# A change to a kernel

A Trainium2 kernel in Tile for eight cores. Each change is traced through the code before it is run; then its result is given, and at the end why.

## The inputs

From the reference program:

~~~python
kernel_name = 'mk_seq_preln_d1_jaxref_r8_0c9815'
~~~

The reference program's inputs, by name, type and shape, before any split over the cores:

~~~text
L0_attn_x: bfloat16 [1, 2048, 256]
L0_attn_Wq: bfloat16 [256, 256]
L0_attn_Wk: bfloat16 [64, 256]
L0_attn_Wv: bfloat16 [64, 256]
L0_attn_Wp: bfloat16 [256, 256]
L0_ffn_gate_w: bfloat16 [16, 256]
L0_ffn_w_gate_up: bfloat16 [16, 256, 352]
L0_ffn_w_down: bfloat16 [16, 176, 256]
L0_ffn_shared_gate_up: bfloat16 [256, 704]
L0_ffn_shared_down: bfloat16 [352, 256]
~~~

## The kernel

This version passes the check below.

~~~python
import numpy as np
import concourse.bass as bass
from concourse import mybir
BF = mybir.dt.bfloat16
F32 = mybir.dt.float32
U32 = mybir.dt.uint32
AF = mybir.ActivationFunctionType
OP = mybir.AluOpType
NC = 8
T = 64
EPS = 1e-5
RATE = [(0, 0), (0, 1), (1, 1), (1, 1)]
def input_shard_spec():
    return {}
def _np_bf16():
    import ml_dtypes
    return ml_dtypes.bfloat16
def _tables():
    half = 8
    inv = 1.0 / 10000.0 ** (np.arange(half) / half)
    tab = np.zeros((NC, 128, 1040), np.float64)
    def rope(tok):
        ang = tok[None, :] * inv[np.arange(16) % 8][:, None]
        return np.cos(ang), np.sin(ang)
    for c in range(NC):
        kt = 256 * c + np.arange(256)
        qt = 8 * np.arange(256) + c
        for o, tok in ((0, kt), (512, qt)):
            cs, sn = rope(tok)
            for h in range(4):
                tab[c, 32 * h : 32 * h + 16, o : o + 256] = cs
                tab[c, 32 * h : 32 * h + 16, o + 256 : o + 512] = sn
        tab[c, :, 1024:1040] = np.arange(128)[:, None] <= (8 * np.arange(16) + c)[None, :]
    return tab.astype(_np_bf16())
def _consts():
    ident = np.eye(128)
    rot = np.zeros((128, 128))
    sel = np.zeros((128, 128))
    for h in range(4):
        for d in range(8):
            rot[32 * h + d + 8, 32 * h + d] = -1.0
            rot[32 * h + d, 32 * h + d + 8] = 1.0
        sel[32 * h + 16, 32 * h : 32 * h + 32] = 1.0
    ones_row = np.zeros((128, 1))
    ones_row[16::32] = 1.0
    iota = np.tile(np.arange(16)[None, :], (128, 1))
    return np.concatenate([ident, rot, sel, ones_row, iota, np.zeros((128, 15))], 1).astype(_np_bf16())
def _units(ci):
    ga, gb = 4 * ci, 4 * ci + 4
    sizes = [(j, 16 * (gb - j)) for j in range(ga, gb)]
    full = [(j, 64) for j in range(ga)]
    units = []
    units.append([sizes[0], sizes[1], sizes[3]])
    rest = [sizes[2]]
    for i in range(0, len(full), 2):
        units.append(full[i : i + 2])
    units.insert(1, rest)
    out = []
    for u in units:
        o, lst = 0, []
        for j, n in u:
            lst.append((j, n, o))
            o += n
        out.append(lst)
    return out
def kernel(tc, ins, outs):
    nc = tc.nc
    x = ins["L0_attn_x"]
    out = outs[0]
    groups = [list(range(NC))]
    tab_d = nc.inline_tensor(_tables(), name="ropetab")
    con_d = nc.inline_tensor(_consts(), name="consts")
    from contextlib import ExitStack
    with ExitStack() as es:
        sb = es.enter_context(tc.sbuf_pool(name="sb", bufs=1))
        wk = es.enter_context(tc.sbuf_pool(name="wk", bufs=2))
        ptp = es.enter_context(tc.sbuf_pool(name="ptp", bufs=3))
        ps_s = es.enter_context(tc.psum_pool(name="ps_s", bufs=2))
        ps_a = es.enter_context(tc.psum_pool(name="ps_a", bufs=1))
        ps_f = es.enter_context(tc.psum_pool(name="ps_f", bufs=2))
        ps_y = es.enter_context(tc.psum_pool(name="ps_y", bufs=1))
        xf = x[0, :, :]
        pid_s = nc.sync.partition_id()
        pid_a = nc.scalar.partition_id()
        x_kv = sb.tile([128, 2, 256], BF, name="x_kv")
        nc.sync.dma_start(
            out=x_kv[:],
            in_=xf.rearrange("(c a p) d -> c p a d", c=8, a=2)[bass.ds(pid_s, 1)].rearrange("c p a d -> (c p) a d"),
        )
        wkp = sb.tile([128, 256], BF, name="wkp")
        nc.vector.memset(wkp[:], 0.0)
        wqp = sb.tile([128, 4, 256], BF, name="wqp")
        nc.vector.memset(wqp[:], 0.0)
        con = sb.tile([128, 416], BF, name="con")
        nc.gpsimd.dma_start(out=con[:], in_=con_d[:, :])
        wv = sb.tile([64, 256], BF, name="wv")
        tab = sb.tile([128, 1040], BF, name="tab")
        nc.scalar.dma_start(out=tab[:], in_=tab_d[bass.ds(pid_a, 1)].rearrange("c p f -> (c p) f"))
        for h in range(4):
            (nc.gpsimd if h % 2 else nc.scalar).dma_start(
                out=wkp[32 * h : 32 * h + 16, :], in_=ins["L0_attn_Wk"][16 * h : 16 * h + 16, :]
            )
        nc.gpsimd.dma_start(out=wv[:], in_=ins["L0_attn_Wv"][:, :])
        x_q = sb.tile([128, 2, 256], BF, name="x_q")
        nc.sync.dma_start(
            out=x_q[:],
            in_=xf.rearrange("(a r c) d -> c r a d", a=2, c=8)[bass.ds(pid_s, 1)].rearrange("c r a d -> (c r) a d"),
        )
        for h in range(4):
            nc.sync.dma_start(
                out=wqp[32 * h : 32 * h + 16, :, :],
                in_=ins["L0_attn_Wq"][64 * h : 64 * h + 64, :].rearrange("(g d) c -> d g c", d=16),
            )
        wp = sb.tile([128, 2, 256], BF, name="wp")
        nc.sync.dma_start(out=wp[:], in_=ins["L0_attn_Wp"].rearrange("(a p) c -> p a c", p=128))
        gw = sb.tile([16, 256], BF, name="gw")
        nc.sync.dma_start(out=gw[:], in_=ins["L0_ffn_gate_w"][:, :])
        xr = sb.tile([128, 4, 256], BF, name="xr")
        for hf in range(2):
            nc.sync.dma_start(
                out=xr[64 * hf : 64 * hf + 64, :, :],
                in_=xf.rearrange("(a r c) d -> c r a d", a=4, c=8)[bass.ds(pid_s, 1)].rearrange(
                    "c r a d -> (c r) a d"
                ),
            )
        ident, irot = con[:, 0:128], con[:, 0:256]
        onesp = con[:, 384:385]
        iota16 = con[:, 385:401]
        mhalf = sb.tile([128, 1], F32, name="mhalf")
        nc.gpsimd.memset(mhalf[:], -0.5)
        pay = sb.tile([128, 400], BF, name="pay")
        nc.gpsimd.memset(pay[:, 256:400], 1.0)
        def layernorm(xin, rows, xn_out):
            st = wk.tile([128, 6], F32, name="st")
            mv = wk.tile([128, 2], F32, name="mv")
            nc.vector.bn_stats(out=st[:rows], in_=xin)
            nc.vector.bn_aggr(out=mv[:rows], in_=st[:rows])
            nc.vector.tensor_scalar(
                out=mv[:rows, 1:2], in0=mv[:rows, 1:2], scalar1=EPS, scalar2=1.0, op0=OP.add, op1=OP.mult
            )
            rs = wk.tile([128, 1], F32, name="rs")
            nc.gpsimd.tensor_tensor(out=rs[:rows], in0=mv[:rows, 1:2], in1=mhalf[:rows], op=OP.pow)
            nc.vector.tensor_scalar(
                out=xn_out, in0=xin, scalar1=mv[:rows, 0:1], scalar2=rs[:rows], op0=OP.subtract, op1=OP.mult
            )
        wkA = sb.tile([128, 2, 256], BF, name="wkA")
        wvT = sb.tile([128, 2, 64], BF, name="wvT")
        pwk = ps_s.tile([128, 2, 512], F32, name="pwk", tag="S")
        for k in range(2):
            nc.tensor.matmul(
                pwk[:, 0, 256 * k : 256 * k + 256],
                lhsT=wkp[:, 128 * k : 128 * k + 128],
                rhs=irot,
                start=True,
                stop=True,
                skip_group_check=True,
            )
        for k in range(2):
            nc.tensor.matmul(
                pwk[:, 1, 64 * k : 64 * k + 64],
                lhsT=wv[:, 128 * k : 128 * k + 128],
                rhs=ident[0:64, 0:64],
                start=True,
                stop=True,
                skip_group_check=True,
            )
        nc.scalar.copy(out=wkA[:].rearrange("p k f -> p (k f)"), in_=pwk[:, 0, :])
        nc.scalar.copy(out=wvT[:].rearrange("p k f -> p (k f)"), in_=pwk[:, 1, 0:128])
        xkn = sb.tile([128, 2, 256], BF, name="xkn")
        for a in range(2):
            layernorm(x_kv[:, a, :], 128, xkn[:, a, :])
        xkT = sb.tile([128, 2, 256], BF, name="xkT")
        px = ps_f.tile([128, 2, 256], BF, name="px", tag="F")
        for a in range(2):
            for k in range(2):
                nc.tensor.transpose(
                    out=px[:, k, 128 * a : 128 * a + 128], in_=xkn[:, a, 128 * k : 128 * k + 128], identity=ident
                )
        nc.scalar.copy(out=xkT[:], in_=px[:])
        pkv = ps_s.tile([128, 2, 512], F32, name="pkv", tag="S")
        for r in range(2):
            for k in range(2):
                nc.tensor.matmul(
                    pkv[:, 0, 256 * r : 256 * r + 256],
                    lhsT=wkA[:, k, 128 * r : 128 * r + 128],
                    rhs=xkT[:, k, :],
                    start=k == 0,
                    stop=k == 1,
                    skip_group_check=True,
                )
        for a in range(2):
            for k in range(2):
                nc.tensor.matmul(
                    pkv[:, 1, 64 * a : 64 * a + 64],
                    lhsT=xkT[:, k, 128 * a : 128 * a + 128],
                    rhs=wvT[:, k, :],
                    start=k == 0,
                    stop=k == 1,
                    skip_group_check=True,
                )
        kc = sb.tile([128, 2, 256], F32, name="kc")
        nc.vector.tensor_tensor(
            out=kc[:].rearrange("p r f -> p (r f)"), in0=pkv[:, 0, :], in1=tab[:, 0:512], op=OP.mult
        )
        nc.vector.scalar_tensor_tensor(
            out=pay[:, 0:256], in0=kc[:, 0, :], scalar=onesp, in1=kc[:, 1, :], op0=OP.add, op1=OP.add
        )
        nc.scalar.copy(
            out=pay[:, 256:392].rearrange("p (a h d) -> p a h d", a=2, h=4)[:, :, :, 0:16],
            in_=pkv[:, 1, 0:128].rearrange("p (a h d) -> p a h d", a=2, h=4),
        )
        every = sb.tile([128, 8, 400], BF, name="every")
        with tc.collective(replica_groups=groups, shared_outs=[every[:]], sems=1) as cc:
            (recv,) = cc.sems
            inc = cc.remote_dma_broadcast_einops(every[:], pay[:], remote_sem=recv, repeat="R p f -> S p R f")
            cc.wait_inc(recv, inc, acquire=[every[:]])
        wqA = sb.tile([128, 2, 4, 256], BF, name="wqA")
        for k in range(2):
            pwq = ps_s.tile([128, 2, 512], F32, name="pwq", tag="S")
            for g in range(4):
                nc.tensor.matmul(
                    pwq[:, g // 2, 256 * (g % 2) : 256 * (g % 2) + 256],
                    lhsT=wqp[:, g, 128 * k : 128 * k + 128],
                    rhs=irot,
                    start=True,
                    stop=True,
                    skip_group_check=True,
                )
            d = wqA[:, k].rearrange("p g f -> p (g f)").rearrange("p (b f) -> p b f", b=2)
            if k == 0:
                nc.scalar.copy(out=d, in_=pwq[:])
            else:
                nc.vector.tensor_copy(out=d, in_=pwq[:])
        xqn = sb.tile([128, 2, 256], BF, name="xqn")
        for a in range(2):
            layernorm(x_q[:, a, :], 128, xqn[:, a, :])
        xqT = sb.tile([128, 2, 256], BF, name="xqT")
        pxq = ps_f.tile([128, 2, 256], BF, name="pxq", tag="F")
        for a in range(2):
            for k in range(2):
                nc.tensor.transpose(
                    out=pxq[:, k, 128 * a : 128 * a + 128], in_=xqn[:, a, 128 * k : 128 * k + 128], identity=ident
                )
        nc.scalar.copy(out=xqT[:], in_=pxq[:])
        qT = sb.tile([128, 4, 256], BF, name="qT")
        for a in range(2):
            asl = slice(128 * a, 128 * a + 128)
            pq = ps_s.tile([128, 2, 512], F32, name="pq", tag="S")
            for r in range(2):
                for g in range(4):
                    for k in range(2):
                        nc.tensor.matmul(
                            pq[:, r, 128 * g : 128 * g + 128],
                            lhsT=wqA[:, k, g, 128 * r : 128 * r + 128],
                            rhs=xqT[:, k, asl],
                            start=k == 0,
                            stop=k == 1,
                            skip_group_check=True,
                        )
            qq = wk.tile([128, 2, 4, 128], F32, name="qq")
            for r in range(2):
                tb = tab[:, 512 + 256 * r + 128 * a : 512 + 256 * r + 128 * a + 128]
                nc.vector.tensor_tensor(
                    out=qq[:, r],
                    in0=pq[:, r, :].rearrange("p (g t) -> p g t", g=4),
                    in1=tb.unsqueeze(1).broadcast_to([128, 4, 128]),
                    op=OP.mult,
                )
            nc.gpsimd.tensor_tensor(out=qT[:, :, asl], in0=qq[:, 0], in1=qq[:, 1], op=OP.add)
        wpp = sb.tile([128, 2, 4, 4, 16], BF, name="wpp")
        for a in range(2):
            nc.gpsimd.tensor_copy(
                out=wpp[:, a].rearrange("p g h d -> p h g d"),
                in_=wp[:, a, :].rearrange("p (h g d) -> p h g d", h=4, g=4),
            )
        pw3 = ps_f.tile([128, 2, 256], BF, name="pw3", tag="F")
        for b in range(2):
            for a in range(2):
                nc.tensor.transpose(
                    out=pw3[:, b, 128 * a : 128 * a + 128],
                    in_=wpp[:, a].rearrange("p g h d -> p (g h d)")[:, 128 * b : 128 * b + 128],
                    identity=ident,
                )
        wpT = sb.tile([128, 2, 256], BF, name="wpT")
        nc.vector.tensor_copy(out=wpT[:], in_=pw3[:])
        pw4 = ps_f.tile([128, 2, 16], BF, name="pw4", tag="F")
        for k in range(2):
            nc.tensor.transpose(out=pw4[:, k, :], in_=gw[:, 128 * k : 128 * k + 128], identity=ident[0:16, 0:16])
        gwT = sb.tile([128, 2, 16], BF, name="gwT")
        nc.vector.tensor_copy(out=gwT[:], in_=pw4[:])
        wgu = sb.tile([128, 2, 16, 352], BF, name="wgu")
        sgu = sb.tile([128, 2, 704], BF, name="sgu")
        wd = sb.tile([128, 2, 13, 256], BF, name="wd")
        tok = every[0:1, 7, 0:1]
        for t in (wgu[0:1, 0, 0, 0:1], sgu[0:1, 0, 0:1], wd[0:1, 0, 0, 0:1]):
            nc.gpsimd.tensor_copy(out=t, in_=tok)
        wgv = ins["L0_ffn_w_gate_up"].rearrange("e (k p) j -> k p e j", k=2)
        for q in range(2):
            for hf in range(2):
                for k in range(2):
                    nc.sync.dma_start(
                        out=wgu[:, k, 8 * hf + 4 * q : 8 * hf + 4 * q + 4, :],
                        in_=wgv[k, :, 8 * hf + 4 * q : 8 * hf + 4 * q + 4, :],
                    )
        nc.sync.dma_start(out=sgu[:], in_=ins["L0_ffn_shared_gate_up"].rearrange("(k p) j -> p k j", k=2))
        wdn = ins["L0_ffn_w_down"].rearrange("e j h -> (e j) h").rearrange("(f s p) h -> p f s h", f=2, p=128)
        sdn = ins["L0_ffn_shared_down"]
        for hf in range(2):
            nc.sync.dma_start(out=wd[:, hf, 0:11, :], in_=wdn[:, hf])
            nc.sync.dma_start(out=wd[:, hf, 11, :], in_=sdn[176 * hf : 176 * hf + 128, :])
            nc.sync.dma_start(out=wd[0:48, hf, 12, :], in_=sdn[176 * hf + 128 : 176 * hf + 176, :])
        mask = tab[:, 1024:1040]
        acc2 = ps_a.tile([128, 2, 4, T], F32, name="acc2")
        nc.vector.memset(acc2[:], 0.0)
        def qk_pair(ci, u, pt, hp):
            q0 = T * ci
            tot = 4 * sum(n for _, n, _ in u)
            s = ps_s.tile([128, 2, 512], F32, name="s", tag="S")
            for j, n, o in u:
                for i in range(2):
                    h = 2 * hp + i
                    hs = slice(32 * h, 32 * h + 32)
                    nc.tensor.matmul(
                        s[:, i, 4 * o : 4 * o + 4 * n].rearrange("p (g n) -> p g n", g=4),
                        lhsT=every[hs, j // 2, 128 * (j % 2) : 128 * (j % 2) + 128],
                        rhs=qT[hs, :, q0 + T - n : q0 + T],
                        start=True,
                        stop=True,
                        skip_group_check=True,
                        tile_position=(32 * h, 0),
                    )
            nc.scalar.activation(
                out=pt[:, 2 * hp : 2 * hp + 2, 0:tot], in_=s[:, :, 0:tot], func=AF.Exp, scale=0.25
            )
            for j, n, o in u:
                if j >= 4 * ci:
                    v = pt[:, 2 * hp : 2 * hp + 2, 4 * o : 4 * o + 4 * n].rearrange("p h (g n) -> p h g n", g=4)
                    v = v[:, :, :, 0:16]
                    nc.gpsimd.tensor_tensor(
                        out=v,
                        in0=v,
                        in1=mask.unsqueeze(1).unsqueeze(1).broadcast_to([128, 2, 4, 16]),
                        op=OP.mult,
                    )
        def av(ci, u, pt, first):
            acc = acc2[:, ci % 2]
            for j, n, o in u:
                vb = 256 + 68 * (j % 2)
                for h in range(4):
                    nc.tensor.matmul(
                        acc[32 * h : 32 * h + 17, :, T - n : T],
                        lhsT=every[:, j // 2, vb + 17 * h : vb + 17 * h + 17],
                        rhs=pt[:, h, 4 * o : 4 * o + 4 * n].rearrange("p (g n) -> p g n", g=4),
                        start=first,
                        stop=False,
                        skip_group_check=True,
                        tile_position=(0, 32 * h),
                    )
                first = False
        def ffn(ci):
            last = ci == 3
            small = nc.vector if last else nc.gpsimd
            accS = wk.tile([128, 4, T], BF, name="accS")
            nc.vector.tensor_copy(out=accS[:], in_=acc2[:, ci % 2])
            yield
            pat = ps_y.tile([64, 4, 128], BF, name="pat", tag="Y")
            for g in range(4):
                nc.tensor.transpose(out=pat[:, g, :], in_=accS[:, g, :], identity=ident)
            pv4 = pat[:].rearrange("p g (h s) -> p g h s", s=32)
            rec = wk.tile([64, 4, 4], F32, name="rec")
            nc.vector.reciprocal(out=rec[:], in_=pv4[:, :, :, 16])
            on = wk.tile([64, 4, 4, 16], BF, name="on")
            nc.vector.tensor_tensor(
                out=on[:],
                in0=pv4[:, :, :, 0:16],
                in1=rec[:].unsqueeze(3).broadcast_to([64, 4, 4, 16]),
                op=OP.mult,
            )
            yield
            pon = ps_y.tile([128, 2, T], BF, name="pon", tag="Y")
            onf = on[:].rearrange("p g h d -> p (g h d)")
            for b in range(2):
                nc.tensor.transpose(out=pon[:, b, :], in_=onf[:, 128 * b : 128 * b + 128], identity=ident[0:64, 0:64])
            oT = wk.tile([128, 2, T], BF, name="oT")
            nc.vector.tensor_copy(out=oT[:], in_=pon[:])
            yield
            pp = ps_y.tile([128, 256], F32, name="pp", tag="Y")
            for b in range(2):
                for hf in range(2):
                    nc.tensor.matmul(
                        pp[64 * hf : 64 * hf + 64, :],
                        lhsT=oT[:, b, :],
                        rhs=wpT[:, b, :],
                        start=b == 0,
                        stop=b == 1,
                        skip_group_check=True,
                        tile_position=(0, 64 * hf),
                    )
            x2 = wk.tile([128, 256], F32, name="x2")
            nc.vector.tensor_tensor(out=x2[:], in0=pp[:], in1=xr[:, ci, :], op=OP.add)
            xn = wk.tile([128, 256], BF, name="xn")
            layernorm(x2[:], 128, xn[:])
            yield
            px2 = ps_y.tile([128, 2, 128], BF, name="px2", tag="Y")
            for k in range(2):
                nc.tensor.transpose(out=px2[:, k, :], in_=xn[:, 128 * k : 128 * k + 128], identity=ident)
            xnT = wk.tile([128, 2, 128], BF, name="xnT")
            nc.vector.tensor_copy(out=xnT[:], in_=px2[:])
            yield
            cs = wk.tile([128, 9], F32, name="cs")
            hh = wk.tile([128, 9, 176], BF, name="hh")
            hf2 = hh[:].rearrange("p e j -> p (e j)")
            hT = wk.tile([128, 13, 128], BF, name="hT")
            def gateup(i, dst):
                for k in range(2):
                    for hf in range(2):
                        if i < 8:
                            rhs = wgu[:, k, 8 * hf + i, :]
                        else:
                            rhs = sgu[:, k, :].rearrange("p (u f j) -> p u f j", u=2, f=2)[:, :, hf, :]
                        nc.tensor.matmul(
                            dst[64 * hf : 64 * hf + 64, :],
                            lhsT=xnT[:, k, 64 * hf : 64 * hf + 64],
                            rhs=rhs,
                            start=k == 0,
                            stop=k == 1,
                            skip_group_check=True,
                            tile_position=(0, 64 * hf),
                        )
            def tanh(i0, c, src):
                th = wk.tile([128, 2, 176], BF, name="th", tag="th")
                nc.scalar.activation(out=th[:, 0:c], in_=src[:, 0:c, 0:176], func=AF.Tanh, scale=0.5)
                return th
            def hmul(i0, c, src, th):
                a1 = wk.tile([128, 2, 176], BF, name="a1", tag="a1")
                nc.vector.scalar_tensor_tensor(
                    out=a1[:, 0:c], in0=th[:, 0:c], scalar=1.0, in1=src[:, 0:c, 0:176], op0=OP.add, op1=OP.mult
                )
                for i in range(c):
                    nc.vector.scalar_tensor_tensor(
                        out=hh[:, i0 + i, :],
                        in0=a1[:, i],
                        scalar=cs[:, i0 + i : i0 + i + 1],
                        in1=src[:, i, 176:352],
                        op0=OP.mult,
                        op1=OP.mult,
                    )
            def hidT(s0, s1):
                ptt = ps_y.tile([128, 5, 128], BF, name="ptt", tag="Y")
                for s in range(s0, s1):
                    w = min(128, 1584 - 128 * s)
                    nc.tensor.transpose(out=ptt[0:w, s - s0, :], in_=hf2[:, 128 * s : 128 * s + w], identity=ident)
                if s1 == 13:
                    nc.vector.tensor_copy(out=hT[:, s0:12, :], in_=ptt[:, 0 : 12 - s0, :])
                    nc.vector.tensor_copy(out=hT[0:48, 12, :], in_=ptt[0:48, 12 - s0, :])
                else:
                    nc.vector.tensor_copy(out=hT[:, s0:s1, :], in_=ptt[:, 0 : s1 - s0, :])
            def router():
                plg = ps_y.tile([128, 16], F32, name="plg", tag="Y")
                for k in range(2):
                    nc.tensor.matmul(plg[:], lhsT=xnT[:, k, :], rhs=gwT[:, k, :], start=k == 0, stop=k == 1)
                lg = wk.tile([128, 16], F32, name="lg")
                nc.vector.tensor_copy(out=lg[:], in_=plg[:])
                mx = wk.tile([128, 8], F32, name="mx")
                mi = wk.tile([128, 8], U32, name="mi")
                nc.vector.max(out=mx[:], in_=lg[:])
                nc.vector.max_index(out=mi[:], in_max=mx[:], in_values=lg[:])
                nm = wk.tile([128, 1], F32, name="nm")
                small.tensor_scalar(out=nm[:], in0=mx[:, 0:1], scalar1=-1.0, scalar2=None, op0=OP.mult)
                ex = wk.tile([128, 16], F32, name="ex")
                sm = wk.tile([128, 1], F32, name="sm")
                nc.scalar.activation(out=ex[:], in_=lg[:], func=AF.Exp, bias=nm[:], accum_out=sm[:])
                mf = wk.tile([128, 2], F32, name="mf")
                small.tensor_copy(out=mf[:], in_=mi[:, 0:2])
                oh = wk.tile([128, 16], F32, name="oh")
                nc.vector.tensor_scalar(out=oh[:], in0=iota16, scalar1=mf[:, 0:1], scalar2=None, op0=OP.is_equal)
                oh2 = wk.tile([128, 16], F32, name="oh2")
                nc.vector.scalar_tensor_tensor(
                    out=oh2[:], in0=iota16, scalar=mf[:, 1:2], in1=oh[:], op0=OP.is_equal, op1=OP.add
                )
                rs2 = wk.tile([128, 1], F32, name="rs2")
                nc.vector.reciprocal(out=rs2[:], in_=sm[:])
                ex2 = wk.tile([128, 16], F32, name="ex2")
                small.tensor_scalar(
                    out=ex2[:], in0=ex[:], scalar1=rs2[:], scalar2=0.5, op0=OP.mult, op1=OP.mult
                )
                nc.gpsimd.memset(cs[:, 8:9], 0.5)
                for hf in range(2):
                    ps = slice(64 * hf, 64 * hf + 64)
                    small.tensor_tensor(
                        out=cs[ps, 0:8],
                        in0=ex2[ps, 8 * hf : 8 * hf + 8],
                        in1=oh2[ps, 8 * hf : 8 * hf + 8],
                        op=OP.mult,
                    )
            if last:
                batches = [(0, 1), (1, 2), (3, 2), (5, 2), (7, 2)]
            else:
                batches = [(i, 1) for i in range(9)]
            prev = None
            tdone = 0
            for bi, (i0, c) in enumerate(batches):
                if last:
                    pg = ps_s.tile([128, 2, 512], F32, name="pg", tag="S")
                else:
                    pg = ps_f.tile([128, 1, 512], F32, name="pg", tag="F")
                for i in range(c):
                    gateup(i0 + i, pg[:, i, 0:352])
                if bi == 0:
                    router()
                if prev is not None:
                    hmul(*prev)
                    have = 176 * prev[0]
                    if have >= 512 * (tdone + 1):
                        hidT(4 * tdone, 4 * tdone + 4)
                        tdone += 1
                th = tanh(i0, c, pg)
                prev = (i0, c, pg, th)
                yield
            hmul(*prev)
            while tdone < 2:
                hidT(4 * tdone, 4 * tdone + 4)
                tdone += 1
            yield
            hidT(8, 13)
            yield
            y = ps_y.tile([128, 256], F32, name="y", tag="Y")
            for s in range(13):
                w = min(128, 1584 - 128 * s)
                for hf in range(2):
                    nc.tensor.matmul(
                        y[64 * hf : 64 * hf + 64, :],
                        lhsT=hT[0:w, s, 64 * hf : 64 * hf + 64],
                        rhs=wd[0:w, hf, s, :],
                        start=s == 0,
                        stop=s == 12,
                        skip_group_check=True,
                        tile_position=(0, 64 * hf),
                    )
            f1 = wk.tile([64, 256], F32, name="f1")
            nc.vector.tensor_tensor(out=f1[:], in0=y[0:64], in1=x2[0:64], op=OP.add)
            fin = wk.tile([64, 256], BF, name="fin")
            nc.vector.tensor_tensor(out=fin[:], in0=f1[:], in1=y[64:128], op=OP.add)
            rc = sb.tile([64, 8, 256], BF, name="rc%d" % ci)
            with tc.collective(replica_groups=groups, shared_outs=[rc[:]], sems=1) as cc:
                (rv,) = cc.sems
                inc = cc.remote_dma_broadcast_einops(rc[:], fin[:], remote_sem=rv, repeat="R p f -> S p R f")
                cc.wait_inc(rv, inc, acquire=[rc[:]])
            r0 = 512 * ci
            nc.sync.dma_start(
                out=out[0, r0 : r0 + 512, :].rearrange("(r c) e -> r c e", c=8),
                in_=rc[:],
            )
        with tc.manual_schedule(
            engines={mybir.EngineType.PE, mybir.EngineType.Activation, mybir.EngineType.DVE}
        ):
            pend = []
            def fill(n):
                while n and pend:
                    try:
                        next(pend[0])
                        n -= 1
                    except StopIteration:
                        pend.pop(0)
            prev = None
            for ci in range(4):
                for ui, u in enumerate(_units(ci)):
                    pt = ptp.tile([128, 4, 512], BF, name="pt")
                    qk_pair(ci, u, pt, 0)
                    fill(RATE[ci][0])
                    qk_pair(ci, u, pt, 1)
                    if prev is not None:
                        av(*prev)
                        if prev[0] != ci:
                            pend.append(ffn(prev[0]))
                            fill(1)
                    fill(RATE[ci][1])
                    prev = (ci, u, pt, ui == 0)
            av(*prev)
            pend.append(ffn(3))
            fill(1000)
~~~

## The check

Each version is built for the chip and then run in the instruction-level simulator with its race detector on. The run must end, and the outputs must be finite and agree with the reference within bounds. A version can fail by a data race, a semaphore race, a deadlock, NaN or inf, wrong values, a read of memory that it has not written, or a refusal by the build. The simulator fills memory that was never written with NaN and refuses most reads of bytes that still belong to an earlier tile. Tile gives a tile its slot at its first write; tiles of one tag take their slots in the order in which the code first writes them, while other ready work may be reordered; a deadlock over slots is found when the kernel is built. The race detector takes semaphore waits and drains, with what follows from them, as order. Queue order serves between TensorE's matmuls and transposes, except in the row-tile case below; on another engine it does not order a compute instruction's write after an earlier compute instruction's read, whatever the distance. It also counts as data races, when nothing orders them, two engines on one PSUM bank and 32-partition quadrant, reads included; two matmuls from different row tiles of one tiling mode into one bank and quadrant; and two Pool instructions in which different Q7 cores both read or both write the same 16 partitions, the cores being counted from each operand's start partition. A wait on an engine's compute instruction covers its earlier compute instructions. Most reads of SBUF or PSUM bytes last written under another tensor's name are refused, padding included.

## Change 1, to the kernel above

~~~diff
--- before.py
+++ after.py
@@ -34,17 +34,23 @@
     return tab.astype(_np_bf16())
 def _consts():
     ident = np.eye(128)
-    rot = np.zeros((128, 128))
-    sel = np.zeros((128, 128))
-    for h in range(4):
-        for d in range(8):
-            rot[32 * h + d + 8, 32 * h + d] = -1.0
-            rot[32 * h + d, 32 * h + d + 8] = 1.0
-        sel[32 * h + 16, 32 * h : 32 * h + 32] = 1.0
+    pk = np.zeros((128, 2, 128))
+    pq = np.zeros((128, 4, 2, 64))
     ones_row = np.zeros((128, 1))
     ones_row[16::32] = 1.0
     iota = np.tile(np.arange(16)[None, :], (128, 1))
-    return np.concatenate([ident, rot, sel, ones_row, iota, np.zeros((128, 15))], 1).astype(_np_bf16())
+    for h in range(4):
+        for d in range(16):
+            src, sg = (d + 8, -1.0) if d < 8 else (d - 8, 1.0)
+            pk[16 * h + d, 0, 32 * h + d] = 1.0
+            pk[16 * h + src, 1, 32 * h + d] = sg
+            if h < 2:
+                for g in range(4):
+                    pq[64 * h + 16 * g + d, g, 0, 32 * h + d] = 1.0
+                    pq[64 * h + 16 * g + src, g, 1, 32 * h + d] = sg
+    return np.concatenate(
+        [ident, pk.reshape(128, 256), ones_row, iota, np.zeros((128, 15)), pq.reshape(128, 512)], 1
+    ).astype(_np_bf16())
 def _units(ci):
     ga, gb = 4 * ci, 4 * ci + 4
     sizes = [(j, 16 * (gb - j)) for j in range(ga, gb)]
@@ -79,42 +85,37 @@
         ps_a = es.enter_context(tc.psum_pool(name="ps_a", bufs=1))
         ps_f = es.enter_context(tc.psum_pool(name="ps_f", bufs=2))
         ps_y = es.enter_context(tc.psum_pool(name="ps_y", bufs=1))
+        es.enter_context(tc.manual_schedule())
         xf = x[0, :, :]
+        mhalf = sb.tile([128, 2], F32, name="mhalf")
+        nc.gpsimd.memset(mhalf[:], -0.5)
+        pay = sb.tile([128, 400], BF, name="pay")
+        nc.gpsimd.memset(pay[:, 256:400], 1.0)
+        con = sb.tile([128, 928], BF, name="con")
+        nc.scalar.dma_start(out=con[:, 0:416], in_=con_d[:, 0:416])
+        wkv = sb.tile([64, 2, 256], BF, name="wkv")
+        nc.scalar.dma_start(out=wkv[:, 0, :], in_=ins["L0_attn_Wk"][:, :])
+        nc.scalar.dma_start(out=wkv[:, 1, :], in_=ins["L0_attn_Wv"][:, :])
+        wq = sb.tile([128, 2, 256], BF, name="wq")
+        nc.scalar.dma_start(out=wq[:], in_=ins["L0_attn_Wq"].rearrange("(a p) c -> p a c", p=128))
+        nc.scalar.dma_start(out=con[:, 416:928], in_=con_d[:, 416:928])
         pid_s = nc.sync.partition_id()
-        pid_a = nc.scalar.partition_id()
         x_kv = sb.tile([128, 2, 256], BF, name="x_kv")
         nc.sync.dma_start(
             out=x_kv[:],
             in_=xf.rearrange("(c a p) d -> c p a d", c=8, a=2)[bass.ds(pid_s, 1)].rearrange("c p a d -> (c p) a d"),
         )
-        wkp = sb.tile([128, 256], BF, name="wkp")
-        nc.vector.memset(wkp[:], 0.0)
-        wqp = sb.tile([128, 4, 256], BF, name="wqp")
-        nc.vector.memset(wqp[:], 0.0)
-        con = sb.tile([128, 416], BF, name="con")
-        nc.gpsimd.dma_start(out=con[:], in_=con_d[:, :])
-        wv = sb.tile([64, 256], BF, name="wv")
         tab = sb.tile([128, 1040], BF, name="tab")
-        nc.scalar.dma_start(out=tab[:], in_=tab_d[bass.ds(pid_a, 1)].rearrange("c p f -> (c p) f"))
-        for h in range(4):
-            (nc.gpsimd if h % 2 else nc.scalar).dma_start(
-                out=wkp[32 * h : 32 * h + 16, :], in_=ins["L0_attn_Wk"][16 * h : 16 * h + 16, :]
-            )
-        nc.gpsimd.dma_start(out=wv[:], in_=ins["L0_attn_Wv"][:, :])
+        nc.sync.dma_start(out=tab[:], in_=tab_d[bass.ds(pid_s, 1)].rearrange("c p f -> (c p) f"))
         x_q = sb.tile([128, 2, 256], BF, name="x_q")
         nc.sync.dma_start(
             out=x_q[:],
             in_=xf.rearrange("(a r c) d -> c r a d", a=2, c=8)[bass.ds(pid_s, 1)].rearrange("c r a d -> (c r) a d"),
         )
-        for h in range(4):
-            nc.sync.dma_start(
-                out=wqp[32 * h : 32 * h + 16, :, :],
-                in_=ins["L0_attn_Wq"][64 * h : 64 * h + 64, :].rearrange("(g d) c -> d g c", d=16),
-            )
         wp = sb.tile([128, 2, 256], BF, name="wp")
-        nc.sync.dma_start(out=wp[:], in_=ins["L0_attn_Wp"].rearrange("(a p) c -> p a c", p=128))
+        nc.scalar.dma_start(out=wp[:], in_=ins["L0_attn_Wp"].rearrange("(a p) c -> p a c", p=128))
         gw = sb.tile([16, 256], BF, name="gw")
-        nc.sync.dma_start(out=gw[:], in_=ins["L0_ffn_gate_w"][:, :])
+        nc.scalar.dma_start(out=gw[:], in_=ins["L0_ffn_gate_w"][:, :])
         xr = sb.tile([128, 4, 256], BF, name="xr")
         for hf in range(2):
             nc.sync.dma_start(
@@ -123,25 +124,31 @@
                     "c r a d -> (c r) a d"
                 ),
             )
-        ident, irot = con[:, 0:128], con[:, 0:256]
+        ident, pK = con[:, 0:128], con[0:64, 128:384]
+        pQ = con[:, 416:928].rearrange("p (g m) -> p g m", g=4)
         onesp = con[:, 384:385]
         iota16 = con[:, 385:401]
-        mhalf = sb.tile([128, 1], F32, name="mhalf")
-        nc.gpsimd.memset(mhalf[:], -0.5)
-        pay = sb.tile([128, 400], BF, name="pay")
-        nc.gpsimd.memset(pay[:, 256:400], 1.0)
-        def layernorm(xin, rows, xn_out):
-            st = wk.tile([128, 6], F32, name="st")
-            mv = wk.tile([128, 2], F32, name="mv")
-            nc.vector.bn_stats(out=st[:rows], in_=xin)
-            nc.vector.bn_aggr(out=mv[:rows], in_=st[:rows])
+        identF = sb.tile([128, 128], F32, name="identF")
+        nc.gpsimd.tensor_copy(out=identF[:], in_=ident)
+        mask = tab[:, 1024:1040]
+        acc2 = ps_a.tile([128, 2, 4, T], F32, name="acc2")
+        nc.vector.memset(acc2[:], 0.0)
+        def ln_stats(xin, n):
+            mv = wk.tile([128, n, 2], F32, name="mv", tag="mv%d" % n)
+            st = wk.tile([128, n, 6], F32, name="st", tag="st%d" % n)
+            for i in range(n):
+                nc.vector.bn_stats(out=st[:, i, :], in_=xin(i))
+            for i in range(n):
+                nc.vector.bn_aggr(out=mv[:, i, :], in_=st[:, i, :])
+            rs = wk.tile([128, n], F32, name="rs", tag="rs%d" % n)
             nc.vector.tensor_scalar(
-                out=mv[:rows, 1:2], in0=mv[:rows, 1:2], scalar1=EPS, scalar2=1.0, op0=OP.add, op1=OP.mult
-            )
-            rs = wk.tile([128, 1], F32, name="rs")
-            nc.gpsimd.tensor_tensor(out=rs[:rows], in0=mv[:rows, 1:2], in1=mhalf[:rows], op=OP.pow)
+                out=rs[:], in0=mv[:, :, 1], scalar1=EPS, scalar2=1.0, op0=OP.add, op1=OP.mult
+            )
+            nc.gpsimd.tensor_tensor(out=rs[:], in0=rs[:], in1=mhalf[:, 0:n], op=OP.pow)
+            return mv, rs
+        def ln_apply(xin, mv, rs, i, o):
             nc.vector.tensor_scalar(
-                out=xn_out, in0=xin, scalar1=mv[:rows, 0:1], scalar2=rs[:rows], op0=OP.subtract, op1=OP.mult
+                out=o, in0=xin, scalar1=mv[:, i, 0:1], scalar2=rs[:, i : i + 1], op0=OP.subtract, op1=OP.mult
             )
         wkA = sb.tile([128, 2, 256], BF, name="wkA")
         wvT = sb.tile([128, 2, 64], BF, name="wvT")
@@ -149,8 +156,8 @@
         for k in range(2):
             nc.tensor.matmul(
                 pwk[:, 0, 256 * k : 256 * k + 256],
-                lhsT=wkp[:, 128 * k : 128 * k + 128],
-                rhs=irot,
+                lhsT=wkv[:, 0, 128 * k : 128 * k + 128],
+                rhs=pK,
                 start=True,
                 stop=True,
                 skip_group_check=True,
@@ -158,7 +165,7 @@
         for k in range(2):
             nc.tensor.matmul(
                 pwk[:, 1, 64 * k : 64 * k + 64],
-                lhsT=wv[:, 128 * k : 128 * k + 128],
+                lhsT=wkv[:, 1, 128 * k : 128 * k + 128],
                 rhs=ident[0:64, 0:64],
                 start=True,
                 stop=True,
@@ -166,9 +173,26 @@
             )
         nc.scalar.copy(out=wkA[:].rearrange("p k f -> p (k f)"), in_=pwk[:, 0, :])
         nc.scalar.copy(out=wvT[:].rearrange("p k f -> p (k f)"), in_=pwk[:, 1, 0:128])
+        wqA = sb.tile([128, 2, 4, 256], BF, name="wqA")
+        for k in range(2):
+            pwq = ps_s.tile([128, 2, 512], F32, name="pwq", tag="S")
+            for g in range(4):
+                o = pwq[:, g // 2, 256 * (g % 2) : 256 * (g % 2) + 256].rearrange("p (r m) -> p r m", r=2)
+                for a in range(2):
+                    nc.tensor.matmul(
+                        o[:, :, 64 * a : 64 * a + 64],
+                        lhsT=wq[:, a, 128 * k : 128 * k + 128],
+                        rhs=pQ[:, g, :].rearrange("p (r m) -> p r m", r=2),
+                        start=True,
+                        stop=True,
+                        skip_group_check=True,
+                    )
+            d = wqA[:, k].rearrange("p g f -> p (g f)").rearrange("p (b f) -> p b f", b=2)
+            nc.scalar.copy(out=d, in_=pwq[:])
+        kmv, krs = ln_stats(lambda i: x_kv[:, i, :], 2)
         xkn = sb.tile([128, 2, 256], BF, name="xkn")
         for a in range(2):
-            layernorm(x_kv[:, a, :], 128, xkn[:, a, :])
+            ln_apply(x_kv[:, a, :], kmv, krs, a, xkn[:, a, :])
         xkT = sb.tile([128, 2, 256], BF, name="xkT")
         px = ps_f.tile([128, 2, 256], BF, name="px", tag="F")
         for a in range(2):
@@ -176,8 +200,19 @@
                 nc.tensor.transpose(
                     out=px[:, k, 128 * a : 128 * a + 128], in_=xkn[:, a, 128 * k : 128 * k + 128], identity=ident
                 )
-        nc.scalar.copy(out=xkT[:], in_=px[:])
+        nc.vector.tensor_copy(out=xkT[:], in_=px[:])
+        qmv, qrs = ln_stats(lambda i: x_q[:, i, :], 2)
         pkv = ps_s.tile([128, 2, 512], F32, name="pkv", tag="S")
+        for a in range(2):
+            for k in range(2):
+                nc.tensor.matmul(
+                    pkv[:, 1, 64 * a : 64 * a + 64],
+                    lhsT=xkT[:, k, 128 * a : 128 * a + 128],
+                    rhs=wvT[:, k, :],
+                    start=k == 0,
+                    stop=k == 1,
+                    skip_group_check=True,
+                )
         for r in range(2):
             for k in range(2):
                 nc.tensor.matmul(
@@ -188,52 +223,25 @@
                     stop=k == 1,
                     skip_group_check=True,
                 )
-        for a in range(2):
-            for k in range(2):
-                nc.tensor.matmul(
-                    pkv[:, 1, 64 * a : 64 * a + 64],
-                    lhsT=xkT[:, k, 128 * a : 128 * a + 128],
-                    rhs=wvT[:, k, :],
-                    start=k == 0,
-                    stop=k == 1,
-                    skip_group_check=True,
-                )
+        nc.scalar.copy(
+            out=pay[:, 256:392].rearrange("p (a h d) -> p a h d", a=2, h=4)[:, :, :, 0:16],
+            in_=pkv[:, 1, 0:128].rearrange("p (a h d) -> p a h d", a=2, h=4),
+        )
         kc = sb.tile([128, 2, 256], F32, name="kc")
         nc.vector.tensor_tensor(
             out=kc[:].rearrange("p r f -> p (r f)"), in0=pkv[:, 0, :], in1=tab[:, 0:512], op=OP.mult
         )
         nc.vector.scalar_tensor_tensor(
             out=pay[:, 0:256], in0=kc[:, 0, :], scalar=onesp, in1=kc[:, 1, :], op0=OP.add, op1=OP.add
-        )
-        nc.scalar.copy(
-            out=pay[:, 256:392].rearrange("p (a h d) -> p a h d", a=2, h=4)[:, :, :, 0:16],
-            in_=pkv[:, 1, 0:128].rearrange("p (a h d) -> p a h d", a=2, h=4),
         )
         every = sb.tile([128, 8, 400], BF, name="every")
         with tc.collective(replica_groups=groups, shared_outs=[every[:]], sems=1) as cc:
             (recv,) = cc.sems
             inc = cc.remote_dma_broadcast_einops(every[:], pay[:], remote_sem=recv, repeat="R p f -> S p R f")
             cc.wait_inc(recv, inc, acquire=[every[:]])
-        wqA = sb.tile([128, 2, 4, 256], BF, name="wqA")
-        for k in range(2):
-            pwq = ps_s.tile([128, 2, 512], F32, name="pwq", tag="S")
-            for g in range(4):
-                nc.tensor.matmul(
-                    pwq[:, g // 2, 256 * (g % 2) : 256 * (g % 2) + 256],
-                    lhsT=wqp[:, g, 128 * k : 128 * k + 128],
-                    rhs=irot,
-                    start=True,
-                    stop=True,
-                    skip_group_check=True,
-                )
-            d = wqA[:, k].rearrange("p g f -> p (g f)").rearrange("p (b f) -> p b f", b=2)
-            if k == 0:
-                nc.scalar.copy(out=d, in_=pwq[:])
-            else:
-                nc.vector.tensor_copy(out=d, in_=pwq[:])
         xqn = sb.tile([128, 2, 256], BF, name="xqn")
         for a in range(2):
-            layernorm(x_q[:, a, :], 128, xqn[:, a, :])
+            ln_apply(x_q[:, a, :], qmv, qrs, a, xqn[:, a, :])
         xqT = sb.tile([128, 2, 256], BF, name="xqT")
         pxq = ps_f.tile([128, 2, 256], BF, name="pxq", tag="F")
         for a in range(2):
@@ -243,58 +251,65 @@
                 )
         nc.scalar.copy(out=xqT[:], in_=pxq[:])
         qT = sb.tile([128, 4, 256], BF, name="qT")
-        for a in range(2):
+        def q_half(a):
             asl = slice(128 * a, 128 * a + 128)
-            pq = ps_s.tile([128, 2, 512], F32, name="pq", tag="S")
+            qq = wk.tile([128, 2, 4, 128], F32, name="qq")
             for r in range(2):
+                pq = ps_f.tile([128, 4, 128], F32, name="pq", tag="F")
                 for g in range(4):
                     for k in range(2):
                         nc.tensor.matmul(
-                            pq[:, r, 128 * g : 128 * g + 128],
+                            pq[:, g, :],
                             lhsT=wqA[:, k, g, 128 * r : 128 * r + 128],
                             rhs=xqT[:, k, asl],
                             start=k == 0,
                             stop=k == 1,
                             skip_group_check=True,
                         )
-            qq = wk.tile([128, 2, 4, 128], F32, name="qq")
-            for r in range(2):
                 tb = tab[:, 512 + 256 * r + 128 * a : 512 + 256 * r + 128 * a + 128]
                 nc.vector.tensor_tensor(
-                    out=qq[:, r],
-                    in0=pq[:, r, :].rearrange("p (g t) -> p g t", g=4),
-                    in1=tb.unsqueeze(1).broadcast_to([128, 4, 128]),
-                    op=OP.mult,
-                )
-            nc.gpsimd.tensor_tensor(out=qT[:, :, asl], in0=qq[:, 0], in1=qq[:, 1], op=OP.add)
+                    out=qq[:, r], in0=pq[:], in1=tb.unsqueeze(1).broadcast_to([128, 4, 128]), op=OP.mult
+                )
+            (nc.gpsimd if a else nc.vector).tensor_tensor(
+                out=qT[:, :, asl], in0=qq[:, 0], in1=qq[:, 1], op=OP.add
+            )
+        q_half(0)
         wpp = sb.tile([128, 2, 4, 4, 16], BF, name="wpp")
+        wpT = sb.tile([128, 2, 256], BF, name="wpT")
+        gwT = sb.tile([128, 2, 16], BF, name="gwT")
         for a in range(2):
             nc.gpsimd.tensor_copy(
                 out=wpp[:, a].rearrange("p g h d -> p h g d"),
                 in_=wp[:, a, :].rearrange("p (h g d) -> p h g d", h=4, g=4),
             )
-        pw3 = ps_f.tile([128, 2, 256], BF, name="pw3", tag="F")
-        for b in range(2):
-            for a in range(2):
+        def other_weights():
+            pw3 = ps_f.tile([128, 2, 256], BF, name="pw3", tag="F")
+            for b in range(2):
+                for a in range(2):
+                    nc.tensor.transpose(
+                        out=pw3[:, b, 128 * a : 128 * a + 128],
+                        in_=wpp[:, a].rearrange("p g h d -> p (g h d)")[:, 128 * b : 128 * b + 128],
+                        identity=ident,
+                    )
+            nc.vector.tensor_copy(out=wpT[:], in_=pw3[:])
+            pw4 = ps_f.tile([128, 2, 16], BF, name="pw4", tag="F")
+            for k in range(2):
                 nc.tensor.transpose(
-                    out=pw3[:, b, 128 * a : 128 * a + 128],
-                    in_=wpp[:, a].rearrange("p g h d -> p (g h d)")[:, 128 * b : 128 * b + 128],
-                    identity=ident,
-                )
-        wpT = sb.tile([128, 2, 256], BF, name="wpT")
-        nc.vector.tensor_copy(out=wpT[:], in_=pw3[:])
-        pw4 = ps_f.tile([128, 2, 16], BF, name="pw4", tag="F")
-        for k in range(2):
-            nc.tensor.transpose(out=pw4[:, k, :], in_=gw[:, 128 * k : 128 * k + 128], identity=ident[0:16, 0:16])
-        gwT = sb.tile([128, 2, 16], BF, name="gwT")
-        nc.vector.tensor_copy(out=gwT[:], in_=pw4[:])
+                    out=pw4[:, k, :], in_=gw[:, 128 * k : 128 * k + 128], identity=ident[0:16, 0:16]
+                )
+            nc.vector.tensor_copy(out=gwT[:], in_=pw4[:])
         wgu = sb.tile([128, 2, 16, 352], BF, name="wgu")
         sgu = sb.tile([128, 2, 704], BF, name="sgu")
         wd = sb.tile([128, 2, 13, 256], BF, name="wd")
-        tok = every[0:1, 7, 0:1]
-        for t in (wgu[0:1, 0, 0, 0:1], sgu[0:1, 0, 0:1], wd[0:1, 0, 0, 0:1]):
-            nc.gpsimd.tensor_copy(out=t, in_=tok)
         wgv = ins["L0_ffn_w_gate_up"].rearrange("e (k p) j -> k p e j", k=2)
+        tok = every[0:1, 7, 0:8]
+        nc.gpsimd.tensor_copy(
+            out=wgu[0:1, :, 0:16:4, 0], in_=tok.rearrange("p (k e) -> p k e", k=2)
+        )
+        nc.gpsimd.tensor_copy(out=sgu[0:1, 0, 0:1], in_=tok[:, 0:1])
+        nc.gpsimd.tensor_copy(
+            out=wd[0:1, :, 10:13, 0], in_=tok[:, 0:6].rearrange("p (k e) -> p k e", k=2)
+        )
         for q in range(2):
             for hf in range(2):
                 for k in range(2):
@@ -309,9 +324,6 @@
             nc.sync.dma_start(out=wd[:, hf, 0:11, :], in_=wdn[:, hf])
             nc.sync.dma_start(out=wd[:, hf, 11, :], in_=sdn[176 * hf : 176 * hf + 128, :])
             nc.sync.dma_start(out=wd[0:48, hf, 12, :], in_=sdn[176 * hf + 128 : 176 * hf + 176, :])
-        mask = tab[:, 1024:1040]
-        acc2 = ps_a.tile([128, 2, 4, T], F32, name="acc2")
-        nc.vector.memset(acc2[:], 0.0)
         def qk_pair(ci, u, pt, hp):
             q0 = T * ci
             tot = 4 * sum(n for _, n, _ in u)
@@ -336,7 +348,7 @@
                 if j >= 4 * ci:
                     v = pt[:, 2 * hp : 2 * hp + 2, 4 * o : 4 * o + 4 * n].rearrange("p h (g n) -> p h g n", g=4)
                     v = v[:, :, :, 0:16]
-                    nc.gpsimd.tensor_tensor(
+                    (nc.gpsimd if ci else nc.vector).tensor_tensor(
                         out=v,
                         in0=v,
                         in1=mask.unsqueeze(1).unsqueeze(1).broadcast_to([128, 2, 4, 16]),
@@ -360,12 +372,12 @@
         def ffn(ci):
             last = ci == 3
             small = nc.vector if last else nc.gpsimd
-            accS = wk.tile([128, 4, T], BF, name="accS")
+            accS = wk.tile([128, 4, T], F32, name="accS")
             nc.vector.tensor_copy(out=accS[:], in_=acc2[:, ci % 2])
             yield
-            pat = ps_y.tile([64, 4, 128], BF, name="pat", tag="Y")
+            pat = ps_y.tile([64, 4, 128], F32, name="pat", tag="Y")
             for g in range(4):
-                nc.tensor.transpose(out=pat[:, g, :], in_=accS[:, g, :], identity=ident)
+                nc.tensor.transpose(out=pat[:, g, :], in_=accS[:, g, :], identity=identF[:])
             pv4 = pat[:].rearrange("p g (h s) -> p g h s", s=32)
             rec = wk.tile([64, 4, 4], F32, name="rec")
             nc.vector.reciprocal(out=rec[:], in_=pv4[:, :, :, 16])
@@ -399,7 +411,8 @@
             x2 = wk.tile([128, 256], F32, name="x2")
             nc.vector.tensor_tensor(out=x2[:], in0=pp[:], in1=xr[:, ci, :], op=OP.add)
             xn = wk.tile([128, 256], BF, name="xn")
-            layernorm(x2[:], 128, xn[:])
+            mv, rs = ln_stats(lambda i: x2[:], 1)
+            ln_apply(x2[:], mv, rs, 0, xn[:])
             yield
             px2 = ps_y.tile([128, 2, 128], BF, name="px2", tag="Y")
             for k in range(2):
@@ -551,31 +564,32 @@
                 out=out[0, r0 : r0 + 512, :].rearrange("(r c) e -> r c e", c=8),
                 in_=rc[:],
             )
-        with tc.manual_schedule(
-            engines={mybir.EngineType.PE, mybir.EngineType.Activation, mybir.EngineType.DVE}
-        ):
-            pend = []
-            def fill(n):
-                while n and pend:
-                    try:
-                        next(pend[0])
-                        n -= 1
-                    except StopIteration:
-                        pend.pop(0)
-            prev = None
-            for ci in range(4):
-                for ui, u in enumerate(_units(ci)):
-                    pt = ptp.tile([128, 4, 512], BF, name="pt")
-                    qk_pair(ci, u, pt, 0)
-                    fill(RATE[ci][0])
-                    qk_pair(ci, u, pt, 1)
-                    if prev is not None:
-                        av(*prev)
-                        if prev[0] != ci:
-                            pend.append(ffn(prev[0]))
-                            fill(1)
-                    fill(RATE[ci][1])
-                    prev = (ci, u, pt, ui == 0)
-            av(*prev)
-            pend.append(ffn(3))
-            fill(1000)
+        pend = []
+        def fill(n):
+            while n and pend:
+                try:
+                    next(pend[0])
+                    n -= 1
+                except StopIteration:
+                    pend.pop(0)
+        prev = None
+        for ci in range(4):
+            for ui, u in enumerate(_units(ci)):
+                pt = ptp.tile([128, 4, 512], BF, name="pt")
+                qk_pair(ci, u, pt, 0)
+                fill(RATE[ci][0])
+                qk_pair(ci, u, pt, 1)
+                if (ci, ui) == (0, 0):
+                    q_half(1)
+                if (ci, ui) == (0, 1):
+                    other_weights()
+                if prev is not None:
+                    av(*prev)
+                    if prev[0] != ci:
+                        pend.append(ffn(prev[0]))
+                        fill(1)
+                fill(RATE[ci][1])
+                prev = (ci, u, pt, ui == 0)
+        av(*prev)
+        pend.append(ffn(3))
+        fill(1000)
~~~

### Trace

**Step 1, the hunks in order.**
- `_consts`: `rot` and `sel` go. `pk` [128,2,128] and `pq` [128,4,2,64] come, and width becomes 928.
- Pool head: `es.enter_context(tc.manual_schedule())` now covers the whole body. `mhalf` is [128,2].
- Loads: `con` comes in two pieces, `wkv` and `wq` replace the padded `wkp`, `wqp`, `wv`, and `tab` moves to sync with `pid_s`.
- `identF` F32 is new. The `acc2` memset moves early.
- `layernorm` splits into `ln_stats` and `ln_apply`, with tags `mv%d`, `st%d`, `rs%d`.
- `pwk` uses `pK`. `pwq` moves ahead of the collective and uses `pQ`. The V matmuls precede K in `pkv`. `xkT` is copied by DVE.
- `q_half` puts `pq` in tag F. `q_half(1)` and `other_weights` run inside the attention loop.
- Token copies become strided.
- The `ci == 0` masks run on DVE. `accS` and `pat` are F32. The loop is dedented.

**Step 2, constant columns.** Widths are ident 0–127, pk 128–383, ones 384, iota 385–400, zeros 401–415, pq 416–927. The reads `con[0:64, 128:384]`, `con[:, 384:385]`, `con[:, 385:401]` and `con[:, 416:928]` match. The DMAs `0:416` and `416:928` fill all 928.

**Step 3, does `pK` reproduce the rotation?** Row `16h+d` of Wk goes to column `32h+d` of block 0. For d=3, h=1, block 1 takes row 16+11=27 with -1 into column 35. The old `rot[32h+d+8, 32h+d] = -1` took padded row 43, which is Wk row 27, into column 35. For d=11 the source is d=3 with +1, the same as before. Only rows 0–63 are nonzero, and `wkv` has 64 partitions. Columns with d≥16 receive zeros, as the padded weights gave.

**Step 4, `pQ`.** Wq row `64H+16g+d` sits at a=H//2, partition `64(H%2)+16g+d`. `pq[64*h+16*g+d, g, 0, 32*h+d]` gives column `32(H%2)+d`. The output slice `64a` adds `64a`, so the result is `32H+d`. For H=3, g=2, d=5: a=1, partition 101, column 37, final 101 = 32·3+5. Block r lands at 128r inside a 256-wide g block, which matches `wqA[:, k, g, 128 * r ...]`. Over a and r every one of the 256 columns is written. Every matmul has `start=True` and none accumulates, so the bank-wide bit clearing that the Trainium skill's PSUM page describes harms nothing.

**Step 5, layer norm.** For n=2, `mv` is [128,2,2] and `mv[:, :, 1]` is [128,2], matching `rs` and `mhalf[:, 0:2]`. For n=1, `mhalf[:, 0:1]`. Every cell of `st`, `mv` and `rs` that is read has been written under its own name. Pool `pow` is in place, elementwise, starting at partition 0, so each core meets its own partitions. The two pointer scalars are both F32. Tags `mv2`, `rs2` hold two tiles in two slots, so `kmv` and `qmv` live together. The router's untagged `rs2` variable also shares the tag string "rs2" in `wk`. Does that collide? Order of first writes under it: `krs`, `qrs`, then ffn(0)'s `rs2`. `krs` and `qrs` have their last readers, the `ln_apply` calls, long before, and the slot is sized to the larger tile. The writer `reciprocal(out=rs2[:])` fills its whole [128,1]. It closes.

**Step 6, can a fully ordered schedule deadlock on slots?** It would need a tile first written before the last access, in program order, of the tile whose slot it takes.
- Tag S: `pwk`, `pwq0`, `pwq1`, `pkv`, then `s`, and last the `pg` tiles of ffn(3). `pwq1` needs `pwk`, whose two ACT copies come earlier. `pkv` needs `pwq0`, copied by ACT earlier. The first `s` needs `pwq1`, the second `pkv`, both read earlier.
- Tag F: `px`, `pxq`, `pq`, `pq`, then the two `pq` of half 1, `pw3`, `pw4`, then the `pg` tiles of ffn(0) to ffn(2). Each reader precedes the tile two places on. For `pg` in batch b, the tile b-2 is read last in `hmul` of batch b-1.
- Tag Y has one slot and its tiles never overlap in the generator. `pend[0]` alone advances to completion.
- `ptp`: `pt` of unit u+3 follows `av` of unit u, issued in iteration u+1.

Sync issues its loads, then the gated weight DMAs, then the outputs, in trace order. Pool's first collective follows the work it needs. All engines follow one linear order, and the eight cores run the same one. No cycle is found.

**Step 7, PSUM space and banks.** S 2×2, F 2×1, Y 1, acc2 1 make 8. `pat` F32 is 4·128·4 = 2048 bytes, one bank. `pq` [128,4,128] F32 is also one bank. In `pkv`, V sits in bank 1, read by ACT, and K in bank 0, read by DVE, so neither meets the other or the PE across banks.

**Step 8, F32 transposes.** `accS` F32, `identF` F32 and `pat` F32 agree; the PSUM page says transposes write the input dtype. `identF` is written by Pool from `ident`. Rows 17–31 of each head quadrant of `acc2` come from the early memset, so the DVE copy into `accS` reads no unwritten bytes. Matmuls with `start=first` clear bits, not data.

**Step 9, `q_half(1)` placement.** ci=0 and 1 read `qT` columns 0–127, half 0. ci=2 reads 128–191, written by half 1 at (0,0). `_units(0)` has two units, so `(0, 1)` occurs and `other_weights` runs before ffn(0), which starts at ci=1 and reads `wpT`, `gwT`. The names are bound in the enclosing scope.

**Step 10, token copies.** `wgu[0:1, :, 0:16:4, 0]` is [1,2,4], from 8 elements. Experts 0, 4, 8, 12 are exactly the first of each DMA's block, for both k. `wd[0:1, :, 10:13, 0]` is [1,2,3] from 6: slot 10 lies in `0:11`, 11 and 12 in their own DMAs. Every token cell is overwritten by its load, which must follow it, so no token value survives. Cells of slot 12 past partition 47 stay unread, since w=48.

**Step 11, other accesses.** The `pay` memset of 256–399 precedes ACT's copy and the broadcast; DVE fills 0–255. DVE masks for ci=0 have both SBUF inputs starting at partition 0. Removed memsets guarded padded weights that no longer exist. The early `acc2` memset owns its bank. The half-buffer reuse keeps the same `fill` calls. SBUF growth is about 1 KiB a slot for `accS` and small tiles.

**Step 12, weighing.** No fault was found. The riskiest new access is the PE's F32 transpose of the partly matmul-written `acc2`, closed by `nc.vector.memset(acc2[:], 0.0)`. Next is slot order under the full manual schedule, closed by step 6. How the builder places collective signals under that schedule is not printed and leaves some doubt. The forecast is that it passes.

Verdict before the run: it passes the check (chance of passing: 84 in 100).

### Result

The version passed the check.

## Why change 1 passed

A near version read memory that it had not written, or went out of bounds:

~~~text
concourse.bass_interp.WorkerFailure: Worker process crashed during simulation: 1 (exit code 1), 2 (exit code 1), 3 (exit code 1), 5 (exit code 1), 6 (exit code 1), 8 (exit code 1)
Worker 1 raised ValueError: wkp_117: access pattern [[8192, 4], [1, 4096]] at element offset 0, with 2-byte elements, spans bytes [0, 8192) of each partition, counted from the tensor's first byte there, but the tensor's bytes there are [0, 512). On trn2 a run past the end does not wrap into the next partition: it lands on whatever is allocated after the tensor in the same one. Keep the access inside the tensor, or allocate one tensor that covers the whole range
[cut]
~~~

From that version to this one:

~~~diff
--- before.py
+++ after.py
@@ -35,15 +35,21 @@
 def _consts():
     ident = np.eye(128)
-    rot = np.zeros((128, 128))
-    sel = np.zeros((128, 128))
-    for h in range(4):
-        for d in range(8):
-            rot[32 * h + d + 8, 32 * h + d] = -1.0
-            rot[32 * h + d, 32 * h + d + 8] = 1.0
-        sel[32 * h + 16, 32 * h : 32 * h + 32] = 1.0
+    pk = np.zeros((128, 2, 128))
+    pq = np.zeros((128, 4, 2, 64))
     ones_row = np.zeros((128, 1))
     ones_row[16::32] = 1.0
     iota = np.tile(np.arange(16)[None, :], (128, 1))
-    return np.concatenate([ident, rot, sel, ones_row, iota, np.zeros((128, 15))], 1).astype(_np_bf16())
+    for h in range(4):
+        for d in range(16):
+            src, sg = (d + 8, -1.0) if d < 8 else (d - 8, 1.0)
+            pk[16 * h + d, 0, 32 * h + d] = 1.0
+            pk[16 * h + src, 1, 32 * h + d] = sg
+            if h < 2:
+                for g in range(4):
+                    pq[64 * h + 16 * g + d, g, 0, 32 * h + d] = 1.0
+                    pq[64 * h + 16 * g + src, g, 1, 32 * h + d] = sg
+    return np.concatenate(
+        [ident, pk.reshape(128, 256), ones_row, iota, np.zeros((128, 15)), pq.reshape(128, 512)], 1
+    ).astype(_np_bf16())
 def _units(ci):
     ga, gb = 4 * ci, 4 * ci + 4
@@ -82,18 +88,16 @@
         es.enter_context(tc.manual_schedule())
         xf = x[0, :, :]
-        wkp = sb.tile([128, 256], BF, name="wkp")
-        nc.vector.memset(wkp[:], 0.0)
-        wqp = sb.tile([128, 4, 256], BF, name="wqp")
-        nc.vector.memset(wqp[:], 0.0)
         mhalf = sb.tile([128, 2], F32, name="mhalf")
         nc.gpsimd.memset(mhalf[:], -0.5)
         pay = sb.tile([128, 400], BF, name="pay")
         nc.gpsimd.memset(pay[:, 256:400], 1.0)
-        con = sb.tile([128, 416], BF, name="con")
-        nc.scalar.dma_start(out=con[:], in_=con_d[:, :])
-        nc.scalar.dma_start(
-            out=wkp[:].rearrange("(h s) c -> h s c", s=32)[:, 0:16, :],
-            in_=ins["L0_attn_Wk"].rearrange("(h d) c -> h d c", d=16),
-        )
+        con = sb.tile([128, 928], BF, name="con")
+        nc.scalar.dma_start(out=con[:, 0:416], in_=con_d[:, 0:416])
+        wkv = sb.tile([64, 2, 256], BF, name="wkv")
+        nc.scalar.dma_start(out=wkv[:, 0, :], in_=ins["L0_attn_Wk"][:, :])
+        nc.scalar.dma_start(out=wkv[:, 1, :], in_=ins["L0_attn_Wv"][:, :])
+        wq = sb.tile([128, 2, 256], BF, name="wq")
+        nc.scalar.dma_start(out=wq[:], in_=ins["L0_attn_Wq"].rearrange("(a p) c -> p a c", p=128))
+        nc.scalar.dma_start(out=con[:, 416:928], in_=con_d[:, 416:928])
         pid_s = nc.sync.partition_id()
         x_kv = sb.tile([128, 2, 256], BF, name="x_kv")
@@ -102,11 +106,4 @@
             in_=xf.rearrange("(c a p) d -> c p a d", c=8, a=2)[bass.ds(pid_s, 1)].rearrange("c p a d -> (c p) a d"),
         )
-        wv = sb.tile([64, 256], BF, name="wv")
-        nc.scalar.dma_start(out=wv[:], in_=ins["L0_attn_Wv"][:, :])
-        for h in range(4):
-            (nc.scalar if h < 2 else nc.sync).dma_start(
-                out=wqp[32 * h : 32 * h + 16, :, :],
-                in_=ins["L0_attn_Wq"][64 * h : 64 * h + 64, :].rearrange("(g d) c -> d g c", d=16),
-            )
         tab = sb.tile([128, 1040], BF, name="tab")
         nc.sync.dma_start(out=tab[:], in_=tab_d[bass.ds(pid_s, 1)].rearrange("c p f -> (c p) f"))
@@ -128,5 +125,6 @@
                 ),
             )
-        ident, irot = con[:, 0:128], con[:, 0:256]
+        ident, pK = con[:, 0:128], con[0:64, 128:384]
+        pQ = con[:, 416:928].rearrange("p (g m) -> p g m", g=4)
         onesp = con[:, 384:385]
         iota16 = con[:, 385:401]
@@ -159,6 +157,6 @@
             nc.tensor.matmul(
                 pwk[:, 0, 256 * k : 256 * k + 256],
-                lhsT=wkp[:, 128 * k : 128 * k + 128],
-                rhs=irot,
+                lhsT=wkv[:, 0, 128 * k : 128 * k + 128],
+                rhs=pK,
                 start=True,
                 stop=True,
@@ -168,5 +166,5 @@
             nc.tensor.matmul(
                 pwk[:, 1, 64 * k : 64 * k + 64],
-                lhsT=wv[:, 128 * k : 128 * k + 128],
+                lhsT=wkv[:, 1, 128 * k : 128 * k + 128],
                 rhs=ident[0:64, 0:64],
                 start=True,
@@ -180,12 +178,14 @@
             pwq = ps_s.tile([128, 2, 512], F32, name="pwq", tag="S")
             for g in range(4):
-                nc.tensor.matmul(
-                    pwq[:, g // 2, 256 * (g % 2) : 256 * (g % 2) + 256],
-                    lhsT=wqp[:, g, 128 * k : 128 * k + 128],
-                    rhs=irot,
-                    start=True,
-                    stop=True,
-                    skip_group_check=True,
-                )
+                o = pwq[:, g // 2, 256 * (g % 2) : 256 * (g % 2) + 256].rearrange("p (r m) -> p r m", r=2)
+                for a in range(2):
+                    nc.tensor.matmul(
+                        o[:, :, 64 * a : 64 * a + 64],
+                        lhsT=wq[:, a, 128 * k : 128 * k + 128],
+                        rhs=pQ[:, g, :].rearrange("p (r m) -> p r m", r=2),
+                        start=True,
+                        stop=True,
+                        skip_group_check=True,
+                    )
             d = wqA[:, k].rearrange("p g f -> p (g f)").rearrange("p (b f) -> p b f", b=2)
             nc.scalar.copy(out=d, in_=pwq[:])
~~~

The place where this could most easily have broken is the load of the padded weights. The near version still loaded Wk into a padded `wkp` with one DMA whose SBUF side was `wkp[:].rearrange("(h s) c -> h s c", s=32)[:, 0:16, :]`. That pattern leads with 4 heads and steps partitions in a later dim. The message shows it as `[[8192, 4], [1, 4096]]`, spanning bytes [0, 8192) where the tensor has [0, 512). 16 rows of 256 elements became a 4096-element run inside one partition. The message says that a run past the end does not wrap into the next partition, and the Trainium skill's SBUF and DMA pages give the rule: partitions come from dim 0 only.

The passing version drops that reshaping. `out=wkv[:, 0, :]` and `out=wq[:]` keep partitions in dim 0; the `(a p)` split of Wq is on the DRAM side. The padding moves into the constants: `pk[16 * h + d, 0, 32 * h + d] = 1.0` and `pq`, applied by the matmuls with `rhs=pK` and `rhs=pQ[:, g, :]`. Because `lhsT` and `rhs` now cover the same 64 or 128 real rows and unused columns get zeros, the removed memsets guard nothing. The older kernel was safe because it issued one DMA per head into `wkp[32 * h : 32 * h + 16, :]`.

On a chip. No chip run of this version is shown, and a pass in the simulator leaves that open.

The trace in hindsight. The forecast was right. Steps 2 to 4 cover the values: column widths and the `pK`, `pQ` permutation were checked by hand, and they hold on recount. The trace did not name the partition rule for the new load patterns, on which the near version failed.

Step 5 holds: the router's `rs2` has its variable name as default tag and so shares the slots of `krs` and `qrs`, and the order of first writes is as stated.

Step 8's "Rows 17–31 of each head quadrant" is right, since `av` writes 17 rows. Step 11 misstates the SBUF growth: `accS` goes from 512 to 1,024 bytes a slot, which is 512 more, and the step leaves out `con`, which grows by 1,024 bytes, and the new `identF` of 512. Step 12 speaks of a PE transpose of `acc2`, but the PE reads `accS`, the copy that DVE makes of it.

Step 12 left open how the builder places collective signals under the full manual schedule; the pass shows that no fault came of it in the simulator.

To carry over. When a change replaces padded SBUF loads, check that every DMA's SBUF side steps partitions in dim 0 only, and that the constants carrying the padding instead match the weight rows one for one.
